# A change to a kernel

A Trainium2 kernel in raw Bass. Each change is traced through the code before it is run; then its result is given, and at the end why.

## The inputs

From the reference program:

~~~python
kernel_name = 'mk_dlrm_tower_d1_rec_r8_64a30c'
~~~

The reference program's inputs, by name, type and shape:

~~~text
r_dense_features: float32 [2048, 128]
ids: int32 [2048, 26]
tbl_0: float32 [1000, 128]
tbl_1: float32 [1250, 128]
tbl_2: float32 [1000, 128]
tbl_3: float32 [125000, 128]
tbl_4: float32 [1250, 128]
tbl_5: float32 [12500, 128]
tbl_6: float32 [1000, 128]
tbl_7: float32 [1000, 128]
tbl_8: float32 [12500, 128]
tbl_9: float32 [12500, 128]
tbl_10: float32 [1250, 128]
tbl_11: float32 [1250, 128]
tbl_12: float32 [1000, 128]
tbl_13: float32 [1000, 128]
tbl_14: float32 [12500, 128]
tbl_15: float32 [1250, 128]
tbl_16: float32 [12500, 128]
tbl_17: float32 [12500, 128]
tbl_18: float32 [1000, 128]
tbl_19: float32 [12500, 128]
tbl_20: float32 [1000, 128]
tbl_21: float32 [12500, 128]
tbl_22: float32 [1000, 128]
tbl_23: float32 [1000, 128]
tbl_24: float32 [1000, 128]
tbl_25: float32 [1000, 128]
W_top1: float32 [607, 512]
b_top1: float32 [512]
W_top2: float32 [512, 256]
b_top2: float32 [256]
W_top3: float32 [256, 1]
~~~

## The kernel

This version passes the check below.

~~~python
from contextlib import ExitStack
import numpy as np
import concourse.bass as bass
import concourse.mybir as mybir
ALU = mybir.AluOpType
ACT = mybir.ActivationFunctionType
F32 = mybir.dt.float32
F32R = mybir.dt.float32r
F16 = mybir.dt.float16
I32 = mybir.dt.int32
P = 128
TABLES = 26
FIELDS = TABLES + 1
SLOTS = 32
TILES_PER_BLOCK = 4
BLOCK = TILES_PER_BLOCK * P
QUAD = 4
GROUPS = P // QUAD
BATCH = 4
BATCHES = GROUPS // BATCH
COLS = FIELDS - 1
PAIRS = FIELDS * (FIELDS - 1) // 2
CHUNKS = 3
PC = PAIRS // CHUNKS
assert PC * CHUNKS == PAIRS and PC <= P
SELECTED = [12, 13, 22, 23, 24, 25]
NS = len(SELECTED)
SELECTED_ROWS = 1000
CELLS = 8
CP = SELECTED_ROWS // CELLS
RING = 4
def in_runs(fields, longest):
    out = []
    for f in fields:
        if out and out[-1][-1] == f - 1 and len(out[-1]) < longest:
            out[-1].append(f)
        else:
            out.append([f])
    return out
LOTS = in_runs([t + 1 for t in range(TABLES) if t not in SELECTED], 4)
SELECTED_RUNS = in_runs([t + 1 for t in SELECTED], NS)
NL = len(LOTS)
FIRST, BETWEEN, LAST = (
    {(0, 0): [("t", 0)], (0, 1): [("t", 1)], (0, 2): [("t", 2)], (0, 3): [("t", 3)],
     (0, 4): [("t", 4), ("t", 5), ("d", 0)],
     (1, 0): [("p", 0)], (1, 1): [("s", 0)], (1, 3): [("s", 1)],
     (2, 0): [("s", 2)], (2, 2): [("s", 3)], (3, 0): [("s", 4)], (3, 2): [("s", 5)]},
    {(0, 0): [("d", 0)], (0, 1): [("p", 0)], (0, 2): [("s", 0)], (0, 4): [("s", 1)],
     (1, 0): [("s", 2)], (1, 1): [("r", 0)], (1, 3): [("r", 1)], (1, 4): [("s", 3)],
     (2, 0): [("r", 2)], (2, 2): [("r", 3)], (2, 3): [("s", 4)],
     (3, 0): [("r", 4)], (3, 1): [("s", 5)], (3, 3): [("r", 5)], (3, 4): [("r", 6)]},
    {(1, 4): [("r", 0)], (2, 1): [("r", 1)], (2, 2): [("r", 2)], (2, 4): [("r", 3)],
     (3, 0): [("r", 4)], (3, 1): [("r", 5)], (3, 2): [("r", 6)]},
)
def batches_at(j, n):
    if j == 0:
        return list(range(BATCHES)) if n == 0 else []
    return [m for m in range(BATCHES) if m * NL // BATCHES == n]
def pair_runs():
    runs, at = [], 0
    for f in range(FIELDS - 1):
        g = f + 1
        while g < FIELDS:
            n = min(FIELDS - g, PC - at % PC)
            runs.append((f, g, n, at // PC, at % PC))
            at += n
            g += n
    assert at == PAIRS
    return runs
RUNS = pair_runs()
def dlrm_tower(nc, r_dense_features, ids, tables, W_top1, b_top1, W_top2, b_top2, W_top3, out):
    B = r_dense_features.shape[0]
    N1, N2 = W_top1.shape[1], W_top2.shape[1]
    TILES = B // P
    BLOCKS = TILES // TILES_PER_BLOCK
    C1, C2 = N1 // P, N2 // P
    assert B == BLOCKS * BLOCK and W_top1.shape[0] == 2 * P + PAIRS
    assert all(tables[t].shape[0] == SELECTED_ROWS == CP * CELLS for t in SELECTED)
    ids_v = ids.rearrange("(p t) f -> p t f", p=P)
    x_v = r_dense_features.rearrange("(p t) d -> p (t d)", p=P)
    out_v = out.rearrange("(p t) o -> p (t o)", p=P)
    gram_dram = nc.dram_tensor("gram_dram", [P, COLS * P], F32, kind="Internal").ap()
    gram_by_field = gram_dram.rearrange("(i f) (g s) -> f g i s", i=QUAD, g=COLS)
    with ExitStack() as ctx:
        def sb(name, shape, dt=F32):
            return ctx.enter_context(nc.sbuf_tensor(name, shape, dt))
        def pb(name, shape):
            return ctx.enter_context(nc.psum_tensor(name, shape, F32))
        def sem(name):
            return ctx.enter_context(nc.semaphore(name))
        ids_all = sb("ids_all", [P, TILES, TABLES], I32)
        ids_now = sb("ids_now", [P, TILES_PER_BLOCK, TABLES], I32)
        ids_float = sb("ids_float", [P, NS, TILES])
        diagonal = sb("diagonal", [P, 2, TILES_PER_BLOCK, P], F16)
        ones_half = sb("ones_half", [P, P], F16)
        row_int = sb("row_int", [P, CELLS], I32)
        row_of = sb("row_of", [P, CELLS])
        xT = sb("xT", [P, BLOCKS, BLOCK])
        rows = sb("rows", [P, 2, TABLES - NS, P])
        table_hi = sb("table_hi", [P, NS, CELLS, P], F32R)
        table_lo = sb("table_lo", [P, NS, CELLS, P], F32R)
        spread = sb("spread", [P, 2, BLOCK], F16)
        onehot = sb("onehot", [P, RING, BLOCK], F32R)
        chosen = sb("chosen", [P, 2, NS, BLOCK])
        eT = sb("eT", [P, 2, GROUPS, QUAD, SLOTS])
        gram = sb("gram", [P, COLS, TILES_PER_BLOCK, GROUPS])
        pairs = sb("pairs", [P, CHUNKS, QUAD, P])
        w1d = sb("w1d", [P, N1])
        w1p = sb("w1p", [P, CHUNKS, N1])
        w2 = sb("w2", [P, C1, N2])
        w3 = sb("w3", [P, C2])
        b1 = sb("b1", [P, C1])
        b2 = sb("b2", [P, C2])
        h1T = sb("h1T", [P, C1, BLOCK])
        h2T = sb("h2T", [P, C2, BLOCK])
        y_all = sb("y_all", [P, TILES])
        ident = sb("ident", [P, P])
        ident_half = sb("ident_half", [P, P], F16)
        x_rows = gram[:, :, :, :].rearrange("p g t q -> p (g t q)")[:, 0:TILES * P]
        raw = [h2T[:, :, :].rearrange("p c s -> p (c s)"),
               pairs[:, 0:2, :, :].rearrange("p c i s -> p (c i s)")]
        w1x = h1T[:, 0:2, :]
        turned = [pb(f"turned{i}", [P, 4, P]) for i in range(2)]
        product = [pb(f"product{i}", [P, 512]) for i in range(2)]
        layer_ps = [pb(f"layer_ps{i}", [P, 512]) for i in range(2)]
        spread_ps = pb("spread_ps", [P, TILES_PER_BLOCK, P])
        chosen_ps = pb("chosen_ps", [P, 512])
        ids_in = sem("ids_in")
        x_in = sem("x_in")
        w_in = sem("w_in")
        raw_in = [sem(f"raw_in{i}") for i in range(2)]
        ident_clear = sem("ident_clear")
        ident_ready = sem("ident_ready")
        row_int_ready = sem("row_int_ready")
        row_of_ready = sem("row_of_ready")
        ident_half_ready = sem("ident_half_ready")
        ids_float_ready = sem("ids_float_ready")
        ones_ready = sem("ones_ready")
        diagonals_made = sem("diagonals_made")
        ids_copied = sem("ids_copied")
        table_hi_ready = sem("table_hi_ready")
        table_lo_ready = sem("table_lo_ready")
        landed = [[sem(f"landed{i}_{n}") for n in range(NL)] for i in range(2)]
        lots_turned = sem("lots_turned")
        pads_clear = sem("pads_clear")
        w1d_ready = sem("w1d_ready")
        xT_filled = [sem("xT_filled_dve"), sem("xT_filled_act")]
        spread_ready = sem("spread_ready")
        spread_out = sem("spread_out")
        onehots_made = sem("onehots_made")
        onehots_used = sem("onehots_used")
        chosen_out = sem("chosen_out")
        eT_filled = [sem("eT_filled_dve"), sem("eT_filled_act")]
        eT_rest = sem("eT_rest")
        products_ready = sem("products_ready")
        products_out = [sem("products_out_dve"), sem("products_out_act")]
        gram_stored = sem("gram_stored")
        gram_free = sem("gram_free")
        pairs_in = [sem(f"pairs_in{c}") for c in range(CHUNKS)]
        layer_ready = sem("layer_ready")
        layer_out = [sem("layer_out_dve"), sem("layer_out_act")]
        out_done = sem("out_done")
        pool_passed = sem("pool_passed")
        sp_passed = sem("sp_passed")
        LOTS_PER_BLOCK = NL * TILES_PER_BLOCK
        BATCHES_PER_BLOCK = BATCHES * TILES_PER_BLOCK
        CELLS_PER_BLOCK = NS * CELLS
        LAYERS = C1 + C2 + 1
        DVE_LAYERS, ACT_LAYERS = (LAYERS + 1) // 2, LAYERS // 2
        WEIGHTS = 7
        assert LOTS_PER_BLOCK % 2 == 0
        row_slot = {f: n for n, f in enumerate(f for lot in LOTS for f in lot)}
        def wait(eng, semaphore, b, per_block, more):
            if isinstance(b, int) and per_block * b + more <= 0:
                return
            eng.wait_ge(semaphore, b * per_block + more)
        def lots_of(j, who):
            return [n for n in range(NL) if (NL * j + n) % 2 == who]
        def by_member(samples):
            return samples.rearrange("p (i t q) -> p i t q", i=QUAD, q=GROUPS)
        def all_blocks(eng, steps):
            steps(0, FIRST)
            with eng.Fori(1, BLOCKS - 1) as b:
                steps(b, BETWEEN)
            steps(BLOCKS - 1, LAST)
        block = ctx.enter_context(nc.Block())
        @block.sync
        def _(sp):
            sp.dma_start(ids_all[:, :, :], ids_v).then_inc(ids_in, 16)
            sp.dma_start(x_rows, x_v).then_inc(x_in, 16)
            for k, t in enumerate(SELECTED):
                if k >= 2:
                    sp.wait_ge(table_hi_ready, k - 1)
                    sp.wait_ge(table_lo_ready, k - 1)
                sp.dma_start(raw[k % 2][0:CP, :], tables[t].rearrange("(p c) d -> p (c d)", p=CP))\
                  .then_inc(raw_in[k % 2], 16)
            sp.dma_start(w1x[:, 0, :], W_top1[0:P, :]).then_inc(w_in, 16)
            sp.dma_start(w1x[:, 1, :], W_top1[P + PAIRS:2 * P + PAIRS, :]).then_inc(w_in, 16)
            sp.dma_start(w1p[0:PC, :, :], W_top1[P:P + PAIRS, :].rearrange("(c p) n -> p c n", p=PC))\
              .then_inc(w_in, 16)
            sp.dma_start(w2[:, :, :], W_top2.rearrange("(c p) n -> p c n", p=P)).then_inc(w_in, 16)
            sp.dma_start(w3[:, :], W_top3.rearrange("(c p) o -> p (c o)", p=P),
                         allow_slow_non_contiguous=True).then_inc(w_in, 16)
            sp.dma_start(b1[:, :], b_top1.rearrange("(c p) -> p c", p=P),
                         allow_slow_non_contiguous=True).then_inc(w_in, 16)
            sp.dma_start(b2[:, :], b_top2.rearrange("(c p) -> p c", p=P),
                         allow_slow_non_contiguous=True).then_inc(w_in, 16)
            def steps(b, work):
                if work is not FIRST:
                    wait(sp, layer_ready, b, LAYERS, C1 + 1 - LAYERS)
                    sp.sem_inc(sp_passed, 1)
                for who in range(2):
                    wait(sp, products_out[who], b, BATCHES_PER_BLOCK, BATCHES_PER_BLOCK)
                sp.sem_inc(sp_passed, 1)
                sp.dma_start(gram_dram, gram[:, :, :, :].rearrange("p g t q -> p (g t q)"))\
                  .then_inc(gram_stored, 16)
                wait(sp, gram_stored, b, 16, 16)
                sp.sem_inc(gram_free, 1)
                for f, g, n, c, row in RUNS:
                    sp.dma_start(pairs[row:row + n, c, :, :], gram_by_field[f, g - 1:g - 1 + n, :, :])\
                      .then_inc(pairs_in[c], 16)
            all_blocks(sp, steps)
            sp.wait_ge(layer_out[0], BLOCKS * DVE_LAYERS + 1)
            sp.dma_start(out_v, y_all[:, :]).then_inc(out_done, 16)
            sp.wait_ge(out_done, 16)
        @block.gpsimd
        def _(pool):
            nc.gpsimd.memset(ident[:, :], 0.0).then_inc(ident_clear, 1)
            pool.wait_ge(ident_clear, 1)
            nc.gpsimd.affine_select(out=ident[:, :], in_=ident[:, :], compare_op=ALU.not_equal, fill=1.0,
                                    base=0, pattern=[[-1, P]], channel_multiplier=1).then_inc(ident_ready, 1)
            nc.gpsimd.iota(row_int[:, :], pattern=[[1, CELLS]], base=0, channel_multiplier=CELLS)\
              .then_inc(row_int_ready, 1)
            pool.wait_ge(ids_in, 16)
            def steps(b):
                for j in range(TILES_PER_BLOCK):
                    wait(pool, lots_turned, b, LOTS_PER_BLOCK, BLOCKS + NL * (j - 3))
                    nc.gpsimd.tensor_copy(ids_now[:, j, :], ids_all[:, bass.ds(b * TILES_PER_BLOCK + j, 1), :])\
                      .then_inc(ids_copied, 1)
                    for n, lot in enumerate(LOTS):
                        if n == 0:
                            wait(pool, ids_copied, b, TILES_PER_BLOCK, j + 1)
                        wait(pool, lots_turned, b, LOTS_PER_BLOCK, BLOCKS + NL * (j - 2) + n + 1)
                        pool.sem_inc(pool_passed, 1)
                        for f in lot:
                            nc.gpsimd.indirect_dma_start(
                                out=rows[:, j % 2, row_slot[f], :], out_offset=None, in_=tables[f - 1],
                                in_offset=bass.IndirectOffsetOnAxis(ap=ids_now[:, j, f - 1:f], axis=0),
                            ).then_inc(landed[j % 2][n], 16)
            steps(0)
            with pool.Fori(1, BLOCKS) as b:
                steps(b)
        def copy_lot(eng, copy, who, b, j, n):
            if n == lots_of(j, who)[0]:
                wait(eng, products_ready, b, BATCHES_PER_BLOCK, BATCHES * (j - 1))
            f0, k = LOTS[n][0], len(LOTS[n])
            wait(eng, lots_turned, b, LOTS_PER_BLOCK, BLOCKS + NL * j + n + 1)
            copy(eT[:, j % 2, :, :, f0:f0 + k].rearrange("p q i f -> p i q f"),
                 turned[who][:, 0:k, :].rearrange("p f (i q) -> p i q f", i=QUAD)).then_inc(eT_filled[who], 1)
        def copy_products(eng, copy, who, b, j, batches):
            for m in batches:
                if j == 0 and m == 0:
                    wait(eng, gram_free, b, 1, 0)
                wait(eng, products_ready, b, BATCHES_PER_BLOCK, j * BATCHES + m + 1)
                for i in (2 * who, 2 * who + 1):
                    part = slice(SLOTS * i, SLOTS * (i + 1))
                    src = product[m % 2][part, 0:BATCH * QUAD * COLS]\
                        .rearrange("p (k i g) -> p k i g", k=BATCH, i=QUAD)[:, :, i, :]
                    dst = gram[part, :, j % TILES_PER_BLOCK, m * BATCH:(m + 1) * BATCH].rearrange("p g k -> p k g")
                    last = copy(dst, src)
                last.then_inc(products_out[who], 1)
        def result_of(c):
            if c < C1:
                return by_member(h1T[:, c, :]), b1[:, c:c + 1]
            return h2T[:, c - C1, :].rearrange("p (t i q) -> p i t q", i=QUAD, q=GROUPS), b2[:, c - C1:c - C1 + 1]
        @block.vector
        def _(dve):
            nc.vector.memset(eT[:, :, :, :, FIELDS:SLOTS].rearrange("p t q i f -> p (t q i) f"), 0.0)\
              .then_inc(pads_clear, 1)
            dve.wait_ge(row_int_ready, 1)
            nc.vector.tensor_copy(row_of[:, :], row_int[:, :]).then_inc(row_of_ready, 1)
            dve.wait_ge(ident_ready, 1)
            nc.vector.tensor_copy(ident_half[:, :], ident[:, :]).then_inc(ident_half_ready, 1)
            dve.wait_ge(ids_in, 16)
            for k, t in enumerate(SELECTED):
                nc.vector.tensor_copy(ids_float[:, k, :], ids_all[:, :, t]).then_inc(ids_float_ready, 1)
            dve.wait_ge(row_of_ready, 1)
            for k in range(0, BLOCKS, 2):
                dve.wait_ge(lots_turned, k + 1)
                nc.vector.tensor_copy(xT[:, k, :].rearrange("p (i t q) -> p t i q", i=QUAD, q=GROUPS),
                                      turned[0][:, :, :].rearrange("p t (i q) -> p t i q", i=QUAD))\
                  .then_inc(xT_filled[0], 1)
            for who in range(2):
                dve.wait_ge(xT_filled[who], BLOCKS // 2)
            def make_onehots(b, k, cells):
                for c in cells:
                    if c == 0:
                        wait(dve, spread_out, b, NS, k + 1)
                    wait(dve, onehots_used, b, CELLS_PER_BLOCK, k * CELLS + c + 1 - RING)
                    nc.vector.tensor_scalar(onehot[:, c % RING, :], spread[:, k % 2, :], row_of[:, c:c + 1], None,
                                            ALU.is_equal).then_inc(onehots_made, 1)
            def select(b, k):
                make_onehots(b, k, range(RING, CELLS))
                if k + 1 < NS:
                    make_onehots(b, k + 1, range(RING))
            def take_in(k):
                dve.wait_ge(table_hi_ready, k + 1)
                nc.vector.tensor_tensor(table_lo[0:CP, k, :, :].rearrange("p c d -> p (c d)"), raw[k % 2][0:CP, :],
                                        table_hi[0:CP, k, :, :].rearrange("p c d -> p (c d)").bitcast(F32),
                                        ALU.subtract).then_inc(table_lo_ready, 1)
                select(0, k)
            nc.vector.memset(ones_half[:, :], 1.0).then_inc(ones_ready, 1)
            make_onehots(0, 0, range(RING))
            def fill_rest(b, j):
                wait(dve, products_ready, b, BATCHES_PER_BLOCK, BATCHES * (j - 1))
                if j == 0:
                    wait(dve, chosen_out, b, NS, NS)
                nc.vector.tensor_copy(
                    eT[:, j % 2, :, :, 0].rearrange("p q i -> p i q"),
                    xT[:, bass.ds(b, 1), :].rearrange("p o (i t q) -> p (o t) i q", i=QUAD, q=GROUPS)[:, j, :, :])
                for k, f in enumerate(f for run in SELECTED_RUNS for f in run):
                    last = nc.vector.tensor_copy(
                        eT[:, j % 2, :, :, f].rearrange("p q i -> p i q"),
                        chosen[:, bass.ds(b % 2, 1), k, j * P:(j + 1) * P].rearrange("p o (i q) -> p (o i) q", i=QUAD))
                last.then_inc(eT_rest, 1)
            def steps(b, work):
                for j in range(TILES_PER_BLOCK):
                    for n in range(NL):
                        if n in lots_of(j, 0):
                            copy_lot(dve, nc.vector.tensor_copy, 0, b, j, n)
                        if n == 1 and (work is not FIRST or j > 0):
                            fill_rest(b, j)
                        for kind, c in work.get((j, n), []):
                            if kind == "t":
                                take_in(c)
                            if kind == "p":
                                make_onehots(b + 1, 0, range(RING))
                            if kind == "s":
                                select(b + 1, c)
                            if kind == "r" and c % 2 == 0:
                                result(b - 1, c)
                        if work is not FIRST or j > 0:
                            copy_products(dve, nc.vector.tensor_copy, 0, b, j - 1, batches_at(j, n))
                    if work is FIRST and j == 0:
                        fill_rest(b, j)
                        dve.wait_ge(w_in, 16 * WEIGHTS)
                        nc.vector.tensor_tensor(w1d[:, :], w1x[:, 0, :], w1x[:, 1, :], ALU.add)\
                          .then_inc(w1d_ready, 1)
            def result(b, c, bank=layer_ps[0][:, :]):
                wait(dve, layer_ready, b, LAYERS, c + 2)
                if c < C1 + C2:
                    dst, bias = result_of(c)
                    nc.vector.tensor_scalar(dst, by_member(bank), bias, 0.0, ALU.add, ALU.max)\
                      .then_inc(layer_out[0], 1)
                else:
                    nc.vector.tensor_copy(y_all[:, bass.ds(b * TILES_PER_BLOCK, TILES_PER_BLOCK)],
                                          layer_ps[0][:, 0:TILES_PER_BLOCK]).then_inc(layer_out[0], 1)
            all_blocks(dve, steps)
            copy_products(dve, nc.vector.tensor_copy, 0, BLOCKS - 1, TILES_PER_BLOCK - 1, range(BATCHES))
            for c in range(0, LAYERS, 2):
                result(BLOCKS - 1, c, turned[0][:, :, :].rearrange("p t s -> p (t s)") if c == 2 else layer_ps[0][:, :])
        @block.scalar
        def _(act):
            for k in range(1, BLOCKS, 2):
                act.wait_ge(lots_turned, k + 1)
                nc.scalar.copy(xT[:, k, :].rearrange("p (i t q) -> p t i q", i=QUAD, q=GROUPS),
                               turned[1][:, :, :].rearrange("p t (i q) -> p t i q", i=QUAD))\
                  .then_inc(xT_filled[1], 1)
            def make_diagonal(b, k):
                wait(act, spread_ready, b, NS, k - 1)
                for t in range(TILES_PER_BLOCK):
                    last = nc.scalar.activation(diagonal[:, k % 2, t, :], ident_half[:, :], ACT.Copy,
                                                scale=ids_float[:, k, bass.ds(b * TILES_PER_BLOCK + t, 1)])
                last.then_inc(diagonals_made, 1)
            def copy_spread(b, k):
                wait(act, spread_ready, b, NS, k + 1)
                wait(act, onehots_made, b, CELLS_PER_BLOCK, (k - 1) * CELLS)
                nc.scalar.copy(spread[:, k % 2, :], spread_ps[:, :, :].rearrange("p t s -> p (t s)"))\
                  .then_inc(spread_out, 1)
            def copy_chosen(b, k):
                wait(act, onehots_used, b, CELLS_PER_BLOCK, (k + 1) * CELLS)
                if k == 0:
                    wait(act, eT_rest, b, TILES_PER_BLOCK, -TILES_PER_BLOCK)
                nc.scalar.copy(chosen[:, bass.ds(b % 2, 1), k, :].rearrange("p o s -> p (o s)"),
                               chosen_ps[:, :]).then_inc(chosen_out, 1)
            def select(b, k):
                if k + 1 < NS:
                    copy_spread(b, k + 1)
                if k + 2 < NS:
                    make_diagonal(b, k + 2)
                copy_chosen(b, k)
            def split(k):
                act.wait_ge(raw_in[k % 2], 16 * (k // 2 + 1))
                nc.scalar.copy(table_hi[0:CP, k, :, :].rearrange("p c d -> p (c d)"), raw[k % 2][0:CP, :])\
                  .then_inc(table_hi_ready, 1)
            act.wait_ge(ident_half_ready, 1)
            act.wait_ge(ids_float_ready, NS)
            make_diagonal(0, 0)
            make_diagonal(0, 1)
            copy_spread(0, 0)
            split(0)
            def result(b, c, bank=layer_ps[1][:, :]):
                wait(act, layer_ready, b, LAYERS, c + 2)
                dst, bias = result_of(c)
                nc.scalar.activation(dst, by_member(bank), ACT.Relu, bias=bias)\
                  .then_inc(layer_out[1], 1)
            def steps(b, work):
                for j in range(TILES_PER_BLOCK):
                    for n in range(NL):
                        if n in lots_of(j, 1):
                            copy_lot(act, nc.scalar.copy, 1, b, j, n)
                        for kind, c in work.get((j, n), []):
                            if kind == "t":
                                if c + 1 < NS:
                                    split(c + 1)
                                select(0, c)
                            if kind == "p":
                                copy_spread(b + 1, 0)
                            if kind == "s":
                                select(b + 1, c)
                            if kind == "r" and c % 2 == 1:
                                result(b - 1, c)
                        if work is not FIRST or j > 0:
                            copy_products(act, nc.scalar.copy, 1, b, j - 1, batches_at(j, n))
                        if ("d", 0) in work.get((j, n), []):
                            make_diagonal(b + 1, 0)
                            make_diagonal(b + 1, 1)
                if work is FIRST:
                    act.wait_ge(w_in, 16 * WEIGHTS)
            all_blocks(act, steps)
            copy_products(act, nc.scalar.copy, 1, BLOCKS - 1, TILES_PER_BLOCK - 1, range(BATCHES))
            for c in range(1, LAYERS, 2):
                result(BLOCKS - 1, c, turned[1][:, :, :].rearrange("p t s -> p (t s)") if c == 3 else layer_ps[1][:, :])
        @block.tensor
        def _(pe):
            for who in range(2):
                pe.sem_inc(layer_out[who], 1)
            pe.sem_inc(layer_ready, 1)
            pe.wait_ge(ident_ready, 1)
            pe.wait_ge(x_in, 16)
            for k in range(BLOCKS):
                if k >= 2:
                    pe.wait_ge(xT_filled[k % 2], k // 2)
                for t in range(TILES_PER_BLOCK):
                    T = k * TILES_PER_BLOCK + t
                    last = nc.tensor.transpose(turned[k % 2][:, t, :], x_rows[:, T * P:(T + 1) * P], ident[:, :])
                last.then_inc(lots_turned, 1)
            for who in range(2):
                pe.wait_ge(xT_filled[who], BLOCKS // 2)
            def spread_ids(b, k):
                wait(pe, spread_out, b, NS, k)
                wait(pe, diagonals_made, b, NS, k + 1)
                nc.tensor.matmul(spread_ps[:, :, :].rearrange("p t s -> p (t s)"), ones_half[:, :],
                                 diagonal[:, k % 2, :, :].rearrange("p t s -> p (t s)"),
                                 start=True, stop=True).then_inc(spread_ready, 1)
            def select(b, k):
                if k + 1 < NS:
                    spread_ids(b, k + 1)
                wait(pe, chosen_out, b, NS, k)
                for c in range(CELLS):
                    wait(pe, onehots_made, b, CELLS_PER_BLOCK, k * CELLS + c + 1)
                    for part in (table_hi, table_lo):
                        last = nc.tensor.matmul(chosen_ps[:, :], part[0:CP, k, c, :], onehot[0:CP, c % RING, :],
                                                start=(c == 0 and part is table_hi),
                                                stop=(c == CELLS - 1 and part is table_lo))
                    last.then_inc(onehots_used, 1)
            def transpose_lot(b, j, n):
                lot = LOTS[n]
                wait(pe, landed[j % 2][n], b, 32 * len(lot), 16 * len(lot) * (j // 2 + 1))
                who, before = (NL * j + n) % 2, (NL * j + n) // 2
                wait(pe, eT_filled[who], b, LOTS_PER_BLOCK // 2, before)
                for k, f in enumerate(lot):
                    last = nc.tensor.transpose(turned[who][:, k, :], rows[:, j % 2, row_slot[f], :], ident[:, :])
                last.then_inc(lots_turned, 1)
            def multiply(b, j, batches):
                if 0 in batches:
                    for who in range(2):
                        wait(pe, eT_filled[who], b, LOTS_PER_BLOCK // 2,
                             sum(len(lots_of(t, who)) for t in range(j + 1)))
                    wait(pe, eT_rest, b, TILES_PER_BLOCK, j + 1)
                for m in batches:
                    for who in range(2):
                        wait(pe, products_out[who], b, BATCHES_PER_BLOCK, j * BATCHES + m - 1)
                    for k in range(BATCH):
                        q = m * BATCH + k
                        last = nc.tensor.matmul(product[m % 2][:, k * QUAD * COLS:(k + 1) * QUAD * COLS],
                                                eT[:, j % 2, q, :, :].rearrange("p i f -> p (i f)"),
                                                eT[:, j % 2, q, :, 1:FIELDS], start=True, stop=True)
                    last.then_inc(products_ready, 1)
            def pairs_back(b, k):
                runs = sum(run[3] == k for run in RUNS)
                wait(pe, pairs_in[k], b, 16 * runs, 16 * runs)
            def first_layer_of_last():
                b = BLOCKS - 1
                banks = [layer_ps[0][:, :], layer_ps[1][:, :]] + \
                        [turned[i][:, :, :].rearrange("p t s -> p (t s)") for i in range(2)]
                for c in range(C1):
                    if c < 2:
                        wait(pe, layer_out[c], b, (DVE_LAYERS, ACT_LAYERS)[c], 1)
                    nc.tensor.matmul(banks[c], w1d[:, c * P:(c + 1) * P], xT[:, b, :], start=True, stop=False)
                for k in range(CHUNKS):
                    pairs_back(b, k)
                    for c in range(C1):
                        last = nc.tensor.matmul(banks[c], w1p[0:PC, k, c * P:(c + 1) * P],
                                                pairs[0:PC, k, :, :].rearrange("p i s -> p (i s)"),
                                                start=False, stop=(k == CHUNKS - 1))
                        if k == CHUNKS - 1:
                            last.then_inc(layer_ready, 1)
            def result(b, c):
                done = {0: DVE_LAYERS, 1: ACT_LAYERS}
                if c < C1:
                    wait(pe, layer_out[c % 2], b, done[c % 2], c // 2 + 1)
                    units = slice(c * P, (c + 1) * P)
                    nc.tensor.matmul(layer_ps[c % 2][:, :], w1d[:, units],
                                     xT[:, bass.ds(b, 1), :].rearrange("p o s -> p (o s)"), start=True, stop=False)
                    for k in range(CHUNKS):
                        if c == 0:
                            pairs_back(b, k)
                        last = nc.tensor.matmul(layer_ps[c % 2][:, :], w1p[0:PC, k, units],
                                                pairs[0:PC, k, :, :].rearrange("p i s -> p (i s)"),
                                                start=False, stop=(k == CHUNKS - 1))
                elif c < C1 + C2:
                    for who in range(2):
                        most = C1 // 2 if who != c % 2 else c // 2
                        wait(pe, layer_out[who], b, done[who], most + 1)
                    for k in range(C1):
                        last = nc.tensor.matmul(layer_ps[c % 2][:, :], w2[:, k, (c - C1) * P:(c - C1 + 1) * P],
                                                h1T[:, k, :], start=(k == 0), stop=(k == C1 - 1))
                else:
                    for who in range(2):
                        wait(pe, layer_out[who], b, done[who], (C1 + C2) // 2 + 1)
                    for t in range(TILES_PER_BLOCK):
                        for k in range(C2):
                            last = nc.tensor.matmul(layer_ps[0][:, t:t + 1], h2T[:, k, t * P:(t + 1) * P],
                                                    w3[:, k:k + 1], start=(k == 0), stop=(k == C2 - 1))
                last.then_inc(layer_ready, 1)
            def take_in(k):
                pe.wait_ge(table_hi_ready, k + 1)
                pe.wait_ge(table_lo_ready, k + 1)
                select(0, k)
            pe.wait_ge(ones_ready, 1)
            pe.wait_ge(pads_clear, 1)
            spread_ids(0, 0)
            def steps(b, work):
                for j in range(TILES_PER_BLOCK):
                    for n in range(NL):
                        transpose_lot(b, j, n)
                        for kind, c in work.get((j, n), []):
                            if kind == "t":
                                take_in(c)
                            if kind == "p":
                                spread_ids(b + 1, 0)
                            if kind == "s":
                                select(b + 1, c)
                            if kind == "r":
                                result(b - 1, c)
                        if work is not FIRST or j > 0:
                            multiply(b, j - 1, batches_at(j, n))
                if work is FIRST:
                    pe.wait_ge(w_in, 16 * WEIGHTS)
                    pe.wait_ge(w1d_ready, 1)
            all_blocks(pe, steps)
            multiply(BLOCKS - 1, TILES_PER_BLOCK - 1, range(BATCHES))
            first_layer_of_last()
            for c in range(C1, LAYERS):
                result(BLOCKS - 1, c)
    return nc
def kernel(**inputs):
    import concourse.bacc as bacc
    from concourse.bass_utils import run_bass_kernel_spmd
    names = ["r_dense_features", "ids"] + [f"tbl_{t}" for t in range(TABLES)] + \
            ["W_top1", "b_top1", "W_top2", "b_top2", "W_top3"]
    nc = bacc.Bacc("TRN2", target_bir_lowering=False, num_devices=1)
    arrays, aps = {}, {}
    for name in names:
        a = np.ascontiguousarray(inputs[name])
        arrays[f"in_{name}"] = a
        aps[name] = nc.dram_tensor(f"in_{name}", a.shape, mybir.dt.from_np(a.dtype), kind="ExternalInput").ap()
    out = nc.dram_tensor("out_y", [inputs["ids"].shape[0], 1], F32, kind="ExternalOutput").ap()
    dlrm_tower(nc, aps["r_dense_features"], aps["ids"], [aps[f"tbl_{t}"] for t in range(TABLES)],
               aps["W_top1"], aps["b_top1"], aps["W_top2"], aps["b_top2"], aps["W_top3"], out)
    return run_bass_kernel_spmd(nc, [arrays], core_ids=[0]).results[0]["out_y"]
~~~

## The check

Each version is built for the chip and then run in the instruction-level simulator with its race detector on. The run must end, and the outputs must be finite and agree with the reference within bounds. A version can fail by a data race, a semaphore race, a deadlock, NaN or inf, wrong values, a read of memory that it has not written, or a refusal by the build. The simulator fills memory that was never written with NaN and refuses most reads of bytes that still belong to an earlier tile. The race detector takes semaphore waits and drains, with what follows from them, as order. Queue order serves between TensorE's matmuls and transposes, except in the row-tile case below; on another engine it does not order a compute instruction's write after an earlier compute instruction's read, whatever the distance. It also counts as data races, when nothing orders them, two engines on one PSUM bank and 32-partition quadrant, reads included; two matmuls from different row tiles of one tiling mode into one bank and quadrant; and two Pool instructions in which different Q7 cores both read or both write the same 16 partitions, the cores being counted from each operand's start partition. A wait on an engine's compute instruction covers its earlier compute instructions. Most reads of SBUF or PSUM bytes last written under another tensor's name are refused, padding included.

## Change 1, to the kernel above

~~~diff
--- before.py
+++ after.py
@@ -28,7 +28,10 @@
 SELECTED_ROWS = 1000
 CELLS = 8
 CP = SELECTED_ROWS // CELLS
-RING = 4
+LEAD = 4
+RING = 6
+assert NS * CELLS % RING == 0
+SPLIT = 3
 def in_runs(fields, longest):
     out = []
     for f in fields:
@@ -49,11 +52,11 @@
      (1, 0): [("s", 2)], (1, 1): [("r", 0)], (1, 3): [("r", 1)], (1, 4): [("s", 3)],
      (2, 0): [("r", 2)], (2, 2): [("r", 3)], (2, 3): [("s", 4)],
      (3, 0): [("r", 4)], (3, 1): [("s", 5)], (3, 3): [("r", 5)], (3, 4): [("r", 6)]},
-    {(1, 4): [("r", 0)], (2, 1): [("r", 1)], (2, 2): [("r", 2)], (2, 4): [("r", 3)],
-     (3, 0): [("r", 4)], (3, 1): [("r", 5)], (3, 2): [("r", 6)]},
+    {(1, 4): [("r", 0)], (2, 0): [("r", 1)], (2, 1): [("r", 2)], (2, 2): [("r", 3)],
+     (2, 3): [("r", 4)], (2, 4): [("r", 5)], (3, 1): [("r", 6)]},
 )
-def batches_at(j, n):
-    if j == 0:
+def batches_at(work, j, n):
+    if j == 0 or work is LAST and j == SPLIT:
         return list(range(BATCHES)) if n == 0 else []
     return [m for m in range(BATCHES) if m * NL // BATCHES == n]
 def pair_runs():
@@ -79,8 +82,9 @@
     ids_v = ids.rearrange("(p t) f -> p t f", p=P)
     x_v = r_dense_features.rearrange("(p t) d -> p (t d)", p=P)
     out_v = out.rearrange("(p t) o -> p (t o)", p=P)
-    gram_dram = nc.dram_tensor("gram_dram", [P, COLS * P], F32, kind="Internal").ap()
-    gram_by_field = gram_dram.rearrange("(i f) (g s) -> f g i s", i=QUAD, g=COLS)
+    gram_dram = nc.dram_tensor("gram_dram", [P, COLS, TILES_PER_BLOCK, GROUPS], F32,
+                              kind="Internal").ap()
+    gram_by_field = gram_dram.rearrange("(i f) g t q -> f g i (t q)", i=QUAD)
     with ExitStack() as ctx:
         def sb(name, shape, dt=F32):
             return ctx.enter_context(nc.sbuf_tensor(name, shape, dt))
@@ -176,6 +180,9 @@
             eng.wait_ge(semaphore, b * per_block + more)
         def lots_of(j, who):
             return [n for n in range(NL) if (NL * j + n) % 2 == who]
+        WHOLE, HEAD, TAIL = (0, TILES_PER_BLOCK), (0, SPLIT), (SPLIT, TILES_PER_BLOCK)
+        def samples_of(tiles):
+            return (tiles[1] - tiles[0]) * P
         def by_member(samples):
             return samples.rearrange("p (i t q) -> p i t q", i=QUAD, q=GROUPS)
         def all_blocks(eng, steps):
@@ -209,18 +216,25 @@
                 if work is not FIRST:
                     wait(sp, layer_ready, b, LAYERS, C1 + 1 - LAYERS)
                     sp.sem_inc(sp_passed, 1)
+                if work is LAST:
+                    relayout(b, b, HEAD)
+                    relayout(b + 1, b, TAIL)
+                else:
+                    relayout(b, b, WHOLE)
+            def relayout(p, b, tiles):
+                t0, t1 = tiles
                 for who in range(2):
-                    wait(sp, products_out[who], b, BATCHES_PER_BLOCK, BATCHES_PER_BLOCK)
+                    wait(sp, products_out[who], b, BATCHES_PER_BLOCK, BATCHES * t1)
                 sp.sem_inc(sp_passed, 1)
-                sp.dma_start(gram_dram, gram[:, :, :, :].rearrange("p g t q -> p (g t q)"))\
-                  .then_inc(gram_stored, 16)
-                wait(sp, gram_stored, b, 16, 16)
+                sp.dma_start(gram_dram[:, :, t0:t1, :], gram[:, :, t0:t1, :]).then_inc(gram_stored, 16)
+                wait(sp, gram_stored, p, 16, 16)
                 sp.sem_inc(gram_free, 1)
                 for f, g, n, c, row in RUNS:
-                    sp.dma_start(pairs[row:row + n, c, :, :], gram_by_field[f, g - 1:g - 1 + n, :, :])\
+                    sp.dma_start(pairs[row:row + n, c, :, t0 * GROUPS:t1 * GROUPS],
+                                 gram_by_field[f, g - 1:g - 1 + n, :, t0 * GROUPS:t1 * GROUPS])\
                       .then_inc(pairs_in[c], 16)
             all_blocks(sp, steps)
-            sp.wait_ge(layer_out[0], BLOCKS * DVE_LAYERS + 1)
+            sp.wait_ge(layer_out[0], (BLOCKS + 1) * DVE_LAYERS + 1)
             sp.dma_start(out_v, y_all[:, :]).then_inc(out_done, 16)
             sp.wait_ge(out_done, 16)
         @block.gpsimd
@@ -269,10 +283,15 @@
                     dst = gram[part, :, j % TILES_PER_BLOCK, m * BATCH:(m + 1) * BATCH].rearrange("p g k -> p k g")
                     last = copy(dst, src)
                 last.then_inc(products_out[who], 1)
-        def result_of(c):
+        def result_of(c, tiles):
+            n = samples_of(tiles)
             if c < C1:
-                return by_member(h1T[:, c, :]), b1[:, c:c + 1]
-            return h2T[:, c - C1, :].rearrange("p (t i q) -> p i t q", i=QUAD, q=GROUPS), b2[:, c - C1:c - C1 + 1]
+                return by_member(h1T[:, c, 0:n]), b1[:, c:c + 1]
+            return h2T[:, c - C1, 0:n].rearrange("p (t i q) -> p i t q", i=QUAD, q=GROUPS), b2[:, c - C1:c - C1 + 1]
+        def bank_of(c, who, last_run):
+            if last_run and c in (2, 3):
+                return turned[who][:, :, :].rearrange("p t s -> p (t s)")
+            return layer_ps[who][:, :]
         @block.vector
         def _(dve):
             nc.vector.memset(eT[:, :, :, :, FIELDS:SLOTS].rearrange("p t q i f -> p (t q i) f"), 0.0)\
@@ -297,12 +316,12 @@
                     if c == 0:
                         wait(dve, spread_out, b, NS, k + 1)
                     wait(dve, onehots_used, b, CELLS_PER_BLOCK, k * CELLS + c + 1 - RING)
-                    nc.vector.tensor_scalar(onehot[:, c % RING, :], spread[:, k % 2, :], row_of[:, c:c + 1], None,
+                    nc.vector.tensor_scalar(onehot[:, (k * CELLS + c) % RING, :], spread[:, k % 2, :], row_of[:, c:c + 1], None,
                                             ALU.is_equal).then_inc(onehots_made, 1)
             def select(b, k):
-                make_onehots(b, k, range(RING, CELLS))
+                make_onehots(b, k, range(LEAD, CELLS))
                 if k + 1 < NS:
-                    make_onehots(b, k + 1, range(RING))
+                    make_onehots(b, k + 1, range(LEAD))
             def take_in(k):
                 dve.wait_ge(table_hi_ready, k + 1)
                 nc.vector.tensor_tensor(table_lo[0:CP, k, :, :].rearrange("p c d -> p (c d)"), raw[k % 2][0:CP, :],
@@ -310,7 +329,7 @@
                                         ALU.subtract).then_inc(table_lo_ready, 1)
                 select(0, k)
             nc.vector.memset(ones_half[:, :], 1.0).then_inc(ones_ready, 1)
-            make_onehots(0, 0, range(RING))
+            make_onehots(0, 0, range(LEAD))
             def fill_rest(b, j):
                 wait(dve, products_ready, b, BATCHES_PER_BLOCK, BATCHES * (j - 1))
                 if j == 0:
@@ -334,31 +353,34 @@
                             if kind == "t":
                                 take_in(c)
                             if kind == "p":
-                                make_onehots(b + 1, 0, range(RING))
+                                make_onehots(b + 1, 0, range(LEAD))
                             if kind == "s":
                                 select(b + 1, c)
                             if kind == "r" and c % 2 == 0:
-                                result(b - 1, c)
+                                result(b - 1, c, b - 1, WHOLE)
                         if work is not FIRST or j > 0:
-                            copy_products(dve, nc.vector.tensor_copy, 0, b, j - 1, batches_at(j, n))
+                            copy_products(dve, nc.vector.tensor_copy, 0, b, j - 1, batches_at(work, j, n))
                     if work is FIRST and j == 0:
                         fill_rest(b, j)
                         dve.wait_ge(w_in, 16 * WEIGHTS)
                         nc.vector.tensor_tensor(w1d[:, :], w1x[:, 0, :], w1x[:, 1, :], ALU.add)\
                           .then_inc(w1d_ready, 1)
-            def result(b, c, bank=layer_ps[0][:, :]):
-                wait(dve, layer_ready, b, LAYERS, c + 2)
+            def result(p, c, b, tiles):
+                n = samples_of(tiles)
+                wait(dve, layer_ready, p, LAYERS, c + 2)
+                bank = bank_of(c, 0, tiles is TAIL)
                 if c < C1 + C2:
-                    dst, bias = result_of(c)
-                    nc.vector.tensor_scalar(dst, by_member(bank), bias, 0.0, ALU.add, ALU.max)\
+                    dst, bias = result_of(c, tiles)
+                    nc.vector.tensor_scalar(dst, by_member(bank[:, 0:n]), bias, 0.0, ALU.add, ALU.max)\
                       .then_inc(layer_out[0], 1)
                 else:
-                    nc.vector.tensor_copy(y_all[:, bass.ds(b * TILES_PER_BLOCK, TILES_PER_BLOCK)],
-                                          layer_ps[0][:, 0:TILES_PER_BLOCK]).then_inc(layer_out[0], 1)
+                    nc.vector.tensor_copy(y_all[:, bass.ds(b * TILES_PER_BLOCK + tiles[0], n // P)],
+                                          bank[:, 0:n // P]).then_inc(layer_out[0], 1)
             all_blocks(dve, steps)
             copy_products(dve, nc.vector.tensor_copy, 0, BLOCKS - 1, TILES_PER_BLOCK - 1, range(BATCHES))
-            for c in range(0, LAYERS, 2):
-                result(BLOCKS - 1, c, turned[0][:, :, :].rearrange("p t s -> p (t s)") if c == 2 else layer_ps[0][:, :])
+            for p, tiles in ((BLOCKS - 1, HEAD), (BLOCKS, TAIL)):
+                for c in range(0, LAYERS, 2):
+                    result(p, c, BLOCKS - 1, tiles)
         @block.scalar
         def _(act):
             for k in range(1, BLOCKS, 2):
@@ -399,10 +421,11 @@
             make_diagonal(0, 1)
             copy_spread(0, 0)
             split(0)
-            def result(b, c, bank=layer_ps[1][:, :]):
-                wait(act, layer_ready, b, LAYERS, c + 2)
-                dst, bias = result_of(c)
-                nc.scalar.activation(dst, by_member(bank), ACT.Relu, bias=bias)\
+            def result(p, c, b, tiles):
+                wait(act, layer_ready, p, LAYERS, c + 2)
+                dst, bias = result_of(c, tiles)
+                bank = bank_of(c, 1, tiles is TAIL)
+                nc.scalar.activation(dst, by_member(bank[:, 0:samples_of(tiles)]), ACT.Relu, bias=bias)\
                   .then_inc(layer_out[1], 1)
             def steps(b, work):
                 for j in range(TILES_PER_BLOCK):
@@ -419,9 +442,9 @@
                             if kind == "s":
                                 select(b + 1, c)
                             if kind == "r" and c % 2 == 1:
-                                result(b - 1, c)
+                                result(b - 1, c, b - 1, WHOLE)
                         if work is not FIRST or j > 0:
-                            copy_products(act, nc.scalar.copy, 1, b, j - 1, batches_at(j, n))
+                            copy_products(act, nc.scalar.copy, 1, b, j - 1, batches_at(work, j, n))
                         if ("d", 0) in work.get((j, n), []):
                             make_diagonal(b + 1, 0)
                             make_diagonal(b + 1, 1)
@@ -429,8 +452,9 @@
                     act.wait_ge(w_in, 16 * WEIGHTS)
             all_blocks(act, steps)
             copy_products(act, nc.scalar.copy, 1, BLOCKS - 1, TILES_PER_BLOCK - 1, range(BATCHES))
-            for c in range(1, LAYERS, 2):
-                result(BLOCKS - 1, c, turned[1][:, :, :].rearrange("p t s -> p (t s)") if c == 3 else layer_ps[1][:, :])
+            for p, tiles in ((BLOCKS - 1, HEAD), (BLOCKS, TAIL)):
+                for c in range(1, LAYERS, 2):
+                    result(p, c, BLOCKS - 1, tiles)
         @block.tensor
         def _(pe):
             for who in range(2):
@@ -460,7 +484,7 @@
                 for c in range(CELLS):
                     wait(pe, onehots_made, b, CELLS_PER_BLOCK, k * CELLS + c + 1)
                     for part in (table_hi, table_lo):
-                        last = nc.tensor.matmul(chosen_ps[:, :], part[0:CP, k, c, :], onehot[0:CP, c % RING, :],
+                        last = nc.tensor.matmul(chosen_ps[:, :], part[0:CP, k, c, :], onehot[0:CP, (k * CELLS + c) % RING, :],
                                                 start=(c == 0 and part is table_hi),
                                                 stop=(c == CELLS - 1 and part is table_lo))
                     last.then_inc(onehots_used, 1)
@@ -487,49 +511,52 @@
                                                 eT[:, j % 2, q, :, :].rearrange("p i f -> p (i f)"),
                                                 eT[:, j % 2, q, :, 1:FIELDS], start=True, stop=True)
                     last.then_inc(products_ready, 1)
-            def pairs_back(b, k):
+            def pairs_back(p, k):
                 runs = sum(run[3] == k for run in RUNS)
-                wait(pe, pairs_in[k], b, 16 * runs, 16 * runs)
-            def first_layer_of_last():
-                b = BLOCKS - 1
-                banks = [layer_ps[0][:, :], layer_ps[1][:, :]] + \
-                        [turned[i][:, :, :].rearrange("p t s -> p (t s)") for i in range(2)]
+                wait(pe, pairs_in[k], p, 16 * runs, 16 * runs)
+            def dense_of(b, tiles):
+                return xT[:, bass.ds(b, 1), :].rearrange("p o (i s) -> p (o i) s", i=QUAD)[
+                    :, :, tiles[0] * GROUPS:tiles[1] * GROUPS]
+            def pairs_of(k, tiles):
+                return pairs[0:PC, k, :, tiles[0] * GROUPS:tiles[1] * GROUPS]
+            def first_layer_at_once(p, b, tiles):
+                n = samples_of(tiles)
                 for c in range(C1):
                     if c < 2:
-                        wait(pe, layer_out[c], b, (DVE_LAYERS, ACT_LAYERS)[c], 1)
-                    nc.tensor.matmul(banks[c], w1d[:, c * P:(c + 1) * P], xT[:, b, :], start=True, stop=False)
+                        wait(pe, layer_out[c], p, (DVE_LAYERS, ACT_LAYERS)[c], 1)
+                    nc.tensor.matmul(bank_of(c, c % 2, True)[:, 0:n], w1d[:, c * P:(c + 1) * P],
+                                     dense_of(b, tiles), start=True, stop=False)
                 for k in range(CHUNKS):
-                    pairs_back(b, k)
+                    pairs_back(p, k)
                     for c in range(C1):
-                        last = nc.tensor.matmul(banks[c], w1p[0:PC, k, c * P:(c + 1) * P],
-                                                pairs[0:PC, k, :, :].rearrange("p i s -> p (i s)"),
-                                                start=False, stop=(k == CHUNKS - 1))
+                        last = nc.tensor.matmul(bank_of(c, c % 2, True)[:, 0:n], w1p[0:PC, k, c * P:(c + 1) * P],
+                                                pairs_of(k, tiles), start=False, stop=(k == CHUNKS - 1))
                         if k == CHUNKS - 1:
                             last.then_inc(layer_ready, 1)
-            def result(b, c):
+            def result(p, c, b, tiles):
+                n = samples_of(tiles)
                 done = {0: DVE_LAYERS, 1: ACT_LAYERS}
                 if c < C1:
-                    wait(pe, layer_out[c % 2], b, done[c % 2], c // 2 + 1)
+                    wait(pe, layer_out[c % 2], p, done[c % 2], c // 2 + 1)
                     units = slice(c * P, (c + 1) * P)
-                    nc.tensor.matmul(layer_ps[c % 2][:, :], w1d[:, units],
-                                     xT[:, bass.ds(b, 1), :].rearrange("p o s -> p (o s)"), start=True, stop=False)
+                    nc.tensor.matmul(layer_ps[c % 2][:, 0:n], w1d[:, units], dense_of(b, tiles),
+                                     start=True, stop=False)
                     for k in range(CHUNKS):
                         if c == 0:
-                            pairs_back(b, k)
-                        last = nc.tensor.matmul(layer_ps[c % 2][:, :], w1p[0:PC, k, units],
-                                                pairs[0:PC, k, :, :].rearrange("p i s -> p (i s)"),
+                            pairs_back(p, k)
+                        last = nc.tensor.matmul(layer_ps[c % 2][:, 0:n], w1p[0:PC, k, units], pairs_of(k, tiles),
                                                 start=False, stop=(k == CHUNKS - 1))
                 elif c < C1 + C2:
                     for who in range(2):
                         most = C1 // 2 if who != c % 2 else c // 2
-                        wait(pe, layer_out[who], b, done[who], most + 1)
+                        wait(pe, layer_out[who], p, done[who], most + 1)
                     for k in range(C1):
-                        last = nc.tensor.matmul(layer_ps[c % 2][:, :], w2[:, k, (c - C1) * P:(c - C1 + 1) * P],
-                                                h1T[:, k, :], start=(k == 0), stop=(k == C1 - 1))
+                        last = nc.tensor.matmul(layer_ps[c % 2][:, 0:n], w2[:, k, (c - C1) * P:(c - C1 + 1) * P],
+                                                h1T[:, k, 0:n], start=(k == 0), stop=(k == C1 - 1))
                 else:
                     for who in range(2):
-                        wait(pe, layer_out[who], b, done[who], (C1 + C2) // 2 + 1)
-                    for t in range(TILES_PER_BLOCK):
+                        wait(pe, layer_out[who], p, done[who], (C1 + C2) // 2 + 1)
+                    for t in range(n // P):
                         for k in range(C2):
                             last = nc.tensor.matmul(layer_ps[0][:, t:t + 1], h2T[:, k, t * P:(t + 1) * P],
                                                     w3[:, k:k + 1], start=(k == 0), stop=(k == C2 - 1))
@@ -553,17 +580,19 @@
                             if kind == "s":
                                 select(b + 1, c)
                             if kind == "r":
-                                result(b - 1, c)
+                                result(b - 1, c, b - 1, WHOLE)
                         if work is not FIRST or j > 0:
-                            multiply(b, j - 1, batches_at(j, n))
+                            multiply(b, j - 1, batches_at(work, j, n))
                 if work is FIRST:
                     pe.wait_ge(w_in, 16 * WEIGHTS)
                     pe.wait_ge(w1d_ready, 1)
             all_blocks(pe, steps)
             multiply(BLOCKS - 1, TILES_PER_BLOCK - 1, range(BATCHES))
-            first_layer_of_last()
+            for c in range(LAYERS):
+                result(BLOCKS - 1, c, BLOCKS - 1, HEAD)
+            first_layer_at_once(BLOCKS, BLOCKS - 1, TAIL)
             for c in range(C1, LAYERS):
-                result(BLOCKS - 1, c)
+                result(BLOCKS, c, BLOCKS - 1, TAIL)
     return nc
 def kernel(**inputs):
     import concourse.bacc as bacc
~~~

### Trace

1. Hunks in order.
 - Constants: LEAD = 4, RING 4 to 6 (`onehot` shape and slots), SPLIT = 3.
 - LAST schedule and `batches_at(work, j, n)`: positions of results; all 8 batches at (3, 0) in LAST.
 - `gram_dram` becomes 4-D, and its view is `f g i (t q)`.
 - SP: `relayout(p, b, tiles)`, twice for the last block (HEAD, TAIL); touches `gram_stored`, `gram_free`, `pairs_in`, `pairs`; the final wait rises.
 - `result_of`, `bank_of`, DVE and ACT `result`: width n, pass index p.
 - One-hots: slot `(k * CELLS + c) % RING` on DVE and PE, lead range 4.
 - PE: `dense_of`, `pairs_of`, `first_layer_at_once`, `result(p, c, b, tiles)`; HEAD through `layer_ps`, TAIL also through `turned`.

2. Space. The results list r0..r6 gives LAYERS = 7; four first-layer banks give C1 = 4, so C2 = 2. `x_rows` needs TILES at most 26, so BLOCKS is 4 or 6 if even. With BLOCKS = 4 the large buffers are eT 32768, table_hi and table_lo 24576 each, chosen 24576, rows 20480, gram 13312, onehot 12288, xT and h1T 8192 each, pairs and w1p 6144 each; with all the rest the sum is 199232 bytes. The skill's SBUF page leaves about 208 KiB, 212992 bytes. BLOCKS = 6 adds 5152. Both fit.

3. One-hot ring: can a slot be rewritten before PE reads it? Index 6 (k=0, c=6) uses slot 0, and DVE first waits `onehots_used` >= 0*48+6+1-6 = 1, which PE posts after both matmuls on index 0. Index 47 uses slot 5; index 48 (next block, k=0, c=0) uses slot 48 % 6 = 0 and waits for 48+1-6 = 43, so index 42, slot 0, is used. The assert 48 % 6 == 0 keeps blocks aligned, and PE's slot expression matches DVE's. The lead stays 4, so the make order is unchanged while each wait is looser: no new cycle.

4. LAST order. At (3, 0) PE multiplies tile 2 in batches 0..7, and DVE and ACT copy batches 0..7 at the same position. Batch m waits for `products_out` of m-2, the usual alternation of the two product banks. The lot-0 copy at j=3 needs `products_ready` only up to 16, tile 1, which PE finished during j=2. Results r1..r5 sit at the same (j, n) on the three engines; r4 on PE at (2,3) needs r2 on DVE at (2,1) and r3 on ACT at (2,2). No cycle appears.

5. DRAM shapes. HEAD store: `gram_dram[:, :, 0:3, :]` and `gram[:, :, 0:3, :]`, both [128, 26, 3, 32]. Loads: `pairs[row:row+n, c, :, 0:96]` is [n, 4, 96] and the source is [n, 4, 96]. TAIL uses 96:128. The field view keeps the row layout g*128 + t*32 + q, identical to before.

6. Values of the split layers. `dense_of` yields [128, 4, 96] for HEAD, columns ordered (i, t, q), matching `pairs_of`. `by_member(bank[:, 0:384])` splits into i=4, t=3, q=32; h2T is stored (t i q), so its 128-wide slices are tiles. Output columns start at b*4+0 for HEAD, width 3, and b*4+3 for TAIL, width 1. All four columns are covered.

7. Layer counts. With BLOCKS = 4: HEAD has p=3, TAIL p=4. PE starts TAIL after `layer_out[0]` >= 4*4+1 = 17 and `layer_out[1]` >= 4*3+1 = 13, that is, all HEAD results are out. h1T and h2T rewrites on DVE and ACT wait for `layer_ready` >= 28+2 and above, after PE's HEAD reads. `turned` was drained: `multiply` for tile 3 waited on `eT_filled`. Final SP wait: 5*4+1 = 21, the initial 1 plus 20 DVE results. These counts agree.

8. gram and gram_dram. HEAD waits for `products_out` >= 3*32+24 = 120; tile 3 then writes another t slice, so the store and the copies touch disjoint bytes. The earlier reads of gram_dram are covered by the SP wait `layer_ready` >= 3*7+5-7 = 19, the four first layers of block 2 (1 + 14 + 4), each after its `pairs_back`. TAIL's store writes t=3, and HEAD's loads read t=0..2. `gram_stored`: each pass is waited before the next store, 64 then 80.

9. `pairs_in`: are HEAD's and TAIL's increments kept apart? In ordinary blocks the loads of block b follow the `layer_ready` wait, which proves PE has passed its `pairs_back` waits of block b-1. In the last block SP runs
 `relayout(b, b, HEAD)` then `relayout(b + 1, b, TAIL)`
with no wait on `layer_ready` between them. TAIL's relayout waits for `products_out` >= 3*32+32 = 128 on both engines and for `gram_stored` >= 80. Neither counts the HEAD loads' increments: `gram_stored` counts only the stores, and the products are copied by DVE and ACT without any need of `pairs`.

10. PE's side. `multiply(BLOCKS - 1, 3, range(BATCHES))` comes before `result(3, 0, 3, HEAD)`, whose `pairs_back(3, k)` waits `pairs_in[k]` >= 16*runs*3 + 16*runs. With R runs in chunk k, HEAD brings the count from 48R to 64R, and TAIL from 64R to 80R on the same semaphore. The tile-3 products can be all out before PE reaches its wait, and then TAIL's increments count towards 64R. In the count, one HEAD load's increment can be replaced by one TAIL load's.

11. Does queue order save it? Both sets are issued by SP, but the skill's DMA page says completion is not FIFO per issuing engine, and that two DMAs in flight sharing one semaphore can let the wait pass before the first has landed. No instruction orders PE's HEAD wait before TAIL's increments. This is a wait that different increments can meet.

12. The remaining place, `pairs` bytes: TAIL writes columns 96:128, last read by block 2's first layers, covered by step 8, and disjoint from HEAD's reads. Those writes are safe in themselves.

13. Weighing. Ring, shapes, layer counts and DRAM order close. The missing order between HEAD's waits on `pairs_in` and TAIL's increments does not depend on a rare schedule for a detector that goes by order. The forecast is a semaphore race on `pairs_in` in the last block.

Verdict before the run: it fails with a semaphore race (chance of passing: 10 in 100).

### Result

The version failed with a semaphore race.

~~~text
SemaphoreRace: SP (I-206) increments semaphore 144:pairs_in0 from 320 to 336 and is not ordered after PE (I-4898)'s wait for it >= 320, which can be met by SP (I-172) (incremented it to 256), SP (I-173) (incremented it to 272), SP (I-174) (incremented it to 288), SP (I-175) (incremented it to 304), SP (I-176) (incremented it to 320) and also by SP (I-173) (incremented it to 272), SP (I-174) (incremented it to 288), SP (I-175) (incremented it to 304), SP (I-176) (incremented it to 320) and this update: on hardware the wait may pass after either.
~~~

## Trying a fix

Steps 9 and 10 found it: PE (I-4898) waits for `pairs_in0` >= 320 for HEAD, and SP (I-206), TAIL's first chunk-0 load, raises it to 336 unordered. TAIL gets its own semaphores; making SP wait for HEAD's loads would also order it.

~~~diff
--- before.py
+++ after.py
@@ -162,4 +162,5 @@
         gram_free = sem("gram_free")
         pairs_in = [sem(f"pairs_in{c}") for c in range(CHUNKS)]
+        tail_in = [sem(f"tail_in{c}") for c in range(CHUNKS)]
         layer_ready = sem("layer_ready")
         layer_out = [sem("layer_out_dve"), sem("layer_out_act")]
@@ -233,5 +234,5 @@
                     sp.dma_start(pairs[row:row + n, c, :, t0 * GROUPS:t1 * GROUPS],
                                  gram_by_field[f, g - 1:g - 1 + n, :, t0 * GROUPS:t1 * GROUPS])\
-                      .then_inc(pairs_in[c], 16)
+                      .then_inc((tail_in if tiles is TAIL else pairs_in)[c], 16)
             all_blocks(sp, steps)
             sp.wait_ge(layer_out[0], (BLOCKS + 1) * DVE_LAYERS + 1)
@@ -528,5 +529,5 @@
                                      dense_of(b, tiles), start=True, stop=False)
                 for k in range(CHUNKS):
-                    pairs_back(p, k)
+                    pe.wait_ge(tail_in[k], 16 * sum(run[3] == k for run in RUNS))
                     for c in range(C1):
                         last = nc.tensor.matmul(bank_of(c, c % 2, True)[:, 0:n], w1p[0:PC, k, c * P:(c + 1) * P],
~~~

Each `tail_in` semaphore receives only TAIL's loads and is waited on once, for all of them, so no surplus increment exists; `pairs_in` now ends at the count HEAD's wait names, for all three chunks. Three more semaphores are needed, and the kernel's declared number stays below the 256 on the core, of which some are reserved. The remaining risk is a fault in TAIL's layers that the stop hid, but their bank, `h1T` and `h2T` waits recount correctly. Chance of passing: 88 in 100.

The patched version passed the check.

The pass confirms that separate semaphores remove the reported race and that no fault hidden behind it fails the check; the patched version was not run on a chip. The patch cures the fault: HEAD's and TAIL's loads no longer raise the same semaphore. It keeps the split, and gives up only three more semaphores.

## Why change 1 failed

For a wait for at least a count, an increment that it did not count is safe if ordered after the wait, or after the increments that the wait counted; this one was neither. Before the change each block had one pass, and from block 1 on its loads stood behind SP's `layer_ready` wait, which follows PE's previous waits.

The trace in hindsight. The forecast was right, by the right cause; steps 9 to 11 decided it. With R = 5 for chunk 0, step 10's 48R, 64R and 80R are 240, 320 and 400. Recounted and agreeing: 199232 bytes, 17, 13, 21, 120, 128, 19, and the 64 and 80 of `gram_stored`.

Step 2 is false in "so BLOCKS is 4 or 6 if even": the bound of 26 tiles also admits 2. The 320 of PE's wait, 16 * 5 * 4, settles BLOCKS as 4, which steps 7 to 10 used as an assumption.

To carry over. When one batch of DMAs per block is split into two on the same semaphore, check that something orders the second batch's increments after the consumer's wait for the first, or after the increments which that wait counts; issue order on SP does not, nor, in the check, did SP's wait for the store between the two batches.
